# Scratch buffers of the FFN weight preparation share slots with later tiles, and a set-up block adds a 16-bit-plane DMA transpose of fp32 data

A Trainium2 kernel in Tile, reviewed for correctness before it was run.

## The reference

~~~python
import numpy as np
import jax
import jax.numpy as jnp
def _softmax(x, axis=-1):
    return jax.nn.softmax(x, axis=axis)
def _gelu(x):
    return jax.nn.gelu(x, approximate=True)
def _silu(x):
    return jax.nn.silu(x)
def _sigmoid(x):
    return jax.nn.sigmoid(x)
def _layernorm(x, axis=-1, eps=1e-05):
    m = jnp.mean(x, axis=axis, keepdims=True)
    v = jnp.var(x, axis=axis, keepdims=True)
    return (x - m) / jnp.sqrt(v + eps)
def _scatter_add(tgt, idx, src, axis=0):
    return tgt.at[idx].add(src)
def _segment_sum(src, seg, n):
    return jax.ops.segment_sum(src, seg, n)
kernel_name = 'mk_seq_preln_d1_jaxref_r8_a25073'
def setup_inputs(seed: int=0):
    np.random.seed(seed)
    _w = jnp.asarray
    def _L0_attn_setup():
        import jax, jax.numpy as jnp
        import numpy as np
        N_HEADS = 16
        N_KV_HEADS = 4
        HEAD_DIM = 128
        D_MODEL = 256
        SINK = 4
        WINDOW = 32
        B, T = (2, 256)
        def _sink_window_mask(t: int) -> jnp.ndarray:
            pos = jnp.arange(t)
            q = pos[:, None]
            k = pos[None, :]
            return (k <= q) & ((k < SINK) | (k >= q - WINDOW + 1))
        def _masked_softmax(scores: jnp.ndarray, mask: jnp.ndarray) -> jnp.ndarray:
            floor = jnp.finfo(scores.dtype).min
            ms = jnp.where(mask, scores, floor)
            row_max = jnp.max(ms, axis=-1, keepdims=True)
            row_max = jnp.where(jnp.isfinite(row_max), row_max, jnp.zeros_like(row_max))
            ex = jnp.exp(ms - row_max) * mask.astype(scores.dtype)
            denom = jnp.maximum(jnp.sum(ex, axis=-1, keepdims=True), 1e-09)
            return ex / denom
        key = jax.random.key(seed)
        k0, k1, k2, k3, k4 = jax.random.split(key, 5)
        s = 1.0 / np.sqrt(D_MODEL)
        return {'x': jax.random.normal(k0, (B, T, D_MODEL), dtype=jnp.float32), 'wq': jax.random.normal(k1, (N_HEADS * HEAD_DIM, D_MODEL), dtype=jnp.float32) * s, 'wk': jax.random.normal(k2, (N_KV_HEADS * HEAD_DIM, D_MODEL), dtype=jnp.float32) * s, 'wv': jax.random.normal(k3, (N_KV_HEADS * HEAD_DIM, D_MODEL), dtype=jnp.float32) * s, 'wo': jax.random.normal(k4, (D_MODEL, N_HEADS * HEAD_DIM), dtype=jnp.float32) * s}
    _L0_attn_in = _L0_attn_setup()
    def _L0_ffn_setup():
        import jax, jax.numpy as jnp
        import numpy as np
        QMAX = 127.0
        QMIN = -128.0
        key = jax.random.key(seed)
        k1, k2, k3 = jax.random.split(key, 3)
        B, N, D, O = (4, 512, 256, 256)
        x = jax.random.normal(k1, (B, N, D), dtype=jnp.float32)
        weight = jax.random.normal(k2, (O, D), dtype=jnp.float32)
        bias = jax.random.normal(k3, (O,), dtype=jnp.float32)
        return {'x': x, 'weight': weight, 'bias': bias}
    _L0_ffn_in = _L0_ffn_setup()
    _d = {'L0_attn_x': _L0_attn_in['x'], 'L0_attn_wq': _L0_attn_in['wq'], 'L0_attn_wk': _L0_attn_in['wk'], 'L0_attn_wv': _L0_attn_in['wv'], 'L0_attn_wo': _L0_attn_in['wo'], 'L0_ffn_weight': _L0_ffn_in['weight'], 'L0_ffn_bias': _L0_ffn_in['bias']}
    _x0 = _d['L0_attn_x']
    _d['L0_attn_x'] = jax.random.normal(jax.random.fold_in(jax.random.key(seed), 1), (16, 256, 256), dtype=_x0.dtype)
    del _x0
    return _d
def reference(L0_attn_x, L0_attn_wq, L0_attn_wk, L0_attn_wv, L0_attn_wo, L0_ffn_weight, L0_ffn_bias):
    def _L0_attn_ref(x, wq, wk, wv, wo):
        import jax, jax.numpy as jnp
        import numpy as np
        N_HEADS = 16
        N_KV_HEADS = 4
        HEAD_DIM = 128
        D_MODEL = 256
        SINK = 4
        WINDOW = 32
        B, T = (2, 256)
        def _sink_window_mask(t: int) -> jnp.ndarray:
            pos = jnp.arange(t)
            q = pos[:, None]
            k = pos[None, :]
            return (k <= q) & ((k < SINK) | (k >= q - WINDOW + 1))
        def _masked_softmax(scores: jnp.ndarray, mask: jnp.ndarray) -> jnp.ndarray:
            floor = jnp.finfo(scores.dtype).min
            ms = jnp.where(mask, scores, floor)
            row_max = jnp.max(ms, axis=-1, keepdims=True)
            row_max = jnp.where(jnp.isfinite(row_max), row_max, jnp.zeros_like(row_max))
            ex = jnp.exp(ms - row_max) * mask.astype(scores.dtype)
            denom = jnp.maximum(jnp.sum(ex, axis=-1, keepdims=True), 1e-09)
            return ex / denom
        b, t, _ = x.shape
        group = N_HEADS // N_KV_HEADS
        q = (x @ wq.T).reshape(b, t, N_HEADS, HEAD_DIM).transpose(0, 2, 1, 3)
        k = (x @ wk.T).reshape(b, t, N_KV_HEADS, HEAD_DIM).transpose(0, 2, 1, 3)
        v = (x @ wv.T).reshape(b, t, N_KV_HEADS, HEAD_DIM).transpose(0, 2, 1, 3)
        k_full = jnp.repeat(k, group, axis=1)
        v_full = jnp.repeat(v, group, axis=1)
        scores = jnp.einsum('bhtd,bhsd->bhts', q, k_full) / np.sqrt(HEAD_DIM)
        mask = _sink_window_mask(t)[None, None, :, :]
        attn = _masked_softmax(scores.astype(jnp.float32), mask).astype(x.dtype)
        out = jnp.einsum('bhts,bhsd->bhtd', attn, v_full)
        out = out.transpose(0, 2, 1, 3).reshape(b, t, N_HEADS * HEAD_DIM)
        return out @ wo.T
    def _L0_ffn_ref(x, weight, bias):
        import jax, jax.numpy as jnp
        import numpy as np
        QMAX = 127.0
        QMIN = -128.0
        w_max = jnp.clip(jnp.max(jnp.abs(weight), axis=1, keepdims=True), 1e-08, None)
        w_scale = w_max / QMAX
        w_q = jnp.clip(jnp.round(weight / w_scale), QMIN, QMAX).astype(jnp.int8)
        w_scale = w_scale.squeeze(1).astype(jnp.float32)
        x_max = jnp.max(jnp.abs(x), axis=2, keepdims=True)
        x_scale = jnp.maximum(x_max / QMAX, 1e-12)
        x_q = jnp.clip(jnp.round(x / x_scale), QMIN, QMAX).astype(jnp.int8)
        acc = jnp.einsum('bnd,od->bno', x_q.astype(jnp.int32), w_q.astype(jnp.int32))
        y = acc.astype(jnp.float32) * x_scale.astype(jnp.float32) * w_scale[None, None, :]
        y = y + bias
        return y.astype(x.dtype)
    x = L0_attn_x
    x = x + _L0_attn_ref(_layernorm(x, axis=-1), L0_attn_wq, L0_attn_wk, L0_attn_wv, L0_attn_wo)
    x = x + _L0_ffn_ref(_layernorm(x, axis=-1), L0_ffn_weight, L0_ffn_bias)
    return x
_drawn_inputs = setup_inputs
def setup_inputs(seed=0):
    import zlib
    import numpy as np
    out = dict(_drawn_inputs(seed))
    spreads = {}
    factors = {}
    for name, (base, spread) in spreads.items():
        noise = np.random.default_rng([zlib.crc32(name.encode()), seed]).standard_normal(out[name].shape)
        drawn = base * np.exp(spread * noise) if base else spread * noise
        out[name] = jnp.asarray(drawn.astype(out[name].dtype))
    for name, factor in factors.items():
        out[name] = (out[name] * factor).astype(out[name].dtype)
    return out
~~~

## The kernel before

This version passed the check below.

~~~python
import math
from contextlib import ExitStack
import concourse.bass as bass
import concourse.tile as tile
from concourse import mybir
from concourse._compat import with_exitstack
from concourse.masks import make_identity
FP = mybir.dt.float32
BF = mybir.dt.bfloat16
AF = mybir.ActivationFunctionType
ALU = mybir.AluOpType
AX = mybir.AxisListType
NEG = -3.0e38
MAGIC = 12582912.0
LN_EPS = 1e-5
def in_written_order(tc):
    last = {}
    for ins in tc.nc.cur_bb.bb.instructions:
        if ins.engine in last:
            tc.add_manual_dep(
                ins, last[ins.engine].name,
                mybir.DependencyInfo(mybir.DependencyClass.NoSync, mybir.DependencyReason.DATA),
                reason="written order",
            )
        last[ins.engine] = ins
@with_exitstack
def kernel_body(
    ctx: ExitStack,
    tc: tile.TileContext,
    x: bass.AP,
    wqT: bass.AP,
    wkT: bass.AP,
    wvT: bass.AP,
    woT: bass.AP,
    wf: bass.AP,
    bias: bass.AP,
    out: bass.AP,
):
    nc = tc.nc
    pe, dve, act, pool, sp = nc.tensor, nc.vector, nc.scalar, nc.gpsimd, nc.sync
    B, T, DM = x.shape
    P = 128
    D = 128
    H = wqT.shape[1] // D
    G = wkT.shape[1] // D
    HG = H // G
    NC = DM // P
    NT = T // P
    SINK, WIN = 4, 32
    assert T == 2 * P and DM == 2 * P and HG == 4
    QB = 32
    NBLK = P // QB
    SB = T // QB
    NK = SINK + 2 * QB
    assert WIN == QB and HG * QB == P
    SCALE = 1.0 / math.sqrt(D)
    const = ctx.enter_context(tc.tile_pool(name="const", bufs=1))
    xp = ctx.enter_context(tc.tile_pool(name="xp", bufs=4))
    p1 = ctx.enter_context(tc.tile_pool(name="p1", bufs=1))
    p2 = ctx.enter_context(tc.tile_pool(name="p2", bufs=2))
    p3 = ctx.enter_context(tc.tile_pool(name="p3", bufs=3))
    ps_s = ctx.enter_context(tc.tile_pool(name="ps_s", bufs=1, space=bass.MemoryType.PSUM))
    ps_t = ctx.enter_context(tc.tile_pool(name="ps_t", bufs=1, space=bass.MemoryType.PSUM))
    ps_y = ctx.enter_context(tc.tile_pool(name="ps_y", bufs=1, space=bass.MemoryType.PSUM))
    ps_q = ctx.enter_context(tc.tile_pool(name="ps_q", bufs=1, space=bass.MemoryType.PSUM))
    ps_m = ctx.enter_context(tc.tile_pool(name="ps_m", bufs=2, space=bass.MemoryType.PSUM))
    x_v = x.rearrange("n (t p) d -> n p t d", p=P)
    out_v = out.rearrange("n (t p) d -> n p t d", p=P)
    xts = {}
    def load_x(n):
        if n < B:
            xts[n] = xp.tile([P, NT, DM], FP, tag="x", name=f"x_{n}")
            sp.dma_start(xts[n], x_v[n])
    xts[0] = xp.tile([P, NT, DM], FP, tag="x", name="x_0")
    for t in range(NT):
        sp.dma_start(xts[0][:, t], x_v[0, :, t])
    wv_sb = const.tile([P, NC, G * D], FP, name="wv_sb")
    sp.dma_start(wv_sb, wvT.rearrange("(c p) n -> p c n", p=P))
    wk_sb = const.tile([P, NC, G * D], FP, name="wk_sb")
    sp.dma_start(wk_sb, wkT.rearrange("(c p) n -> p c n", p=P))
    wq_sb = const.tile([P, NC, H * D], FP, name="wq_sb")
    wqT_v = wqT.rearrange("(c p) n -> p c n", p=P)
    for g in range(G):
        sl = slice(g * HG * D, (g + 1) * HG * D)
        sp.dma_start(wq_sb[:, :, sl], wqT_v[:, :, sl])
    load_x(1)
    wo_sb = const.tile([P, H, DM], FP, name="wo_sb")
    wf_sb = p1.tile([P, NC, DM], FP, name="wf_sb")
    bias_bc = const.tile([P, DM], FP, name="bias_bc")
    def other_loads():
        woT_v = woT.rearrange("(h p) n -> p h n", p=P)
        for g in range(G):
            sp.dma_start(wo_sb[:, g * HG : (g + 1) * HG, :], woT_v[:, g * HG : (g + 1) * HG, :])
        sp.dma_start(wf_sb, wf.rearrange("(c p) d -> p c d", p=P))
        sp.dma_start(bias_bc, bias.partition_broadcast(P))
    ident = const.tile([P, P], FP, name="ident")
    make_identity(nc, ident)
    ident16 = const.tile([P, P], BF, name="ident16")
    ones = const.tile([P, P], FP, name="ones")
    masks = const.tile([P, NT, NBLK, NK], FP, name="masks")
    half = const.tile([P, NT], FP, name="half")
    pool.memset(half, -0.5)
    root = const.tile([P, 1], FP, name="root")
    pool.memset(root, 0.5)
    floor = const.tile([P, NBLK], FP, name="floor")
    pool.memset(floor, 1e-9)
    magic = const.tile([P, 1], FP, name="magic")
    pool.memset(magic, MAGIC)
    def keep(ap, base, cm, step):
        pool.affine_select(
            out=ap, in_=ap, compare_op=ALU.is_ge, fill=NEG, base=base,
            pattern=[[step, ap.shape[1]]], channel_multiplier=cm,
        )
    def mask_steps():
        def build(b):
            pool.memset(masks[:, 0, b, :], 0.0)
            if b < 2:
                pool.memset(masks[:, 0, b, 0:SINK], NEG)
            if b == 0:
                pool.memset(masks[:, 0, b, SINK : SINK + QB], NEG)
            for h in range(HG):
                m = masks[h * QB : (h + 1) * QB, 0, b, :]
                keep(m[:, SINK:], QB, 1, -1)
                if b == 1:
                    keep(m[:, 2 * SINK :], SINK - 1, -1, 1)
                elif b == 2:
                    keep(m[:, SINK:], -1, -1, 1)
        def others():
            like = masks[:, 0, 2:3, :]
            pool.tensor_copy(masks[:, 0, 3:, :], like)
            pool.tensor_copy(masks[:, 1], like.to_broadcast([P, NBLK, NK]))
            pool.tensor_copy(ident16, ident)
            pool.memset(ones, 1.0)
        return [lambda b=b: build(b) for b in (2, 0, 1)] + [others]
    def statistics(src, tiles, tag, eng=pool):
        st = p2.tile([P, NT, nc.vector.BN_STATS_DIM], FP, tag="st", name=f"st_{tag}")
        mv = p3.tile([P, NT, nc.vector.BN_AGGR_DIM], FP, tag="mv", name=f"mv_{tag}")
        for j in tiles:
            dve.bn_stats(st[:, j, :], src[:, j, :])
        for j in tiles:
            dve.bn_aggr(mv[:, j, :], st[:, j, :])
        js = slice(tiles[0], tiles[-1] + 1)
        eng.tensor_scalar(mv[:, js, 1], mv[:, js, 1], LN_EPS, None, ALU.add)
        pool.tensor_tensor(mv[:, js, 1], mv[:, js, 1], half[:, js], ALU.pow)
        return mv
    def standardise(dst, src, mv, tiles):
        for j in tiles:
            dve.tensor_scalar(dst[:, j, :], src[:, j, :], mv[:, j, 0:1], mv[:, j, 1:2], ALU.subtract, ALU.mult)
    wqfT = const.tile([P, NC, DM], BF, name="wqfT")
    wsc_bc = const.tile([P, DM], FP, name="wsc_bc")
    def ffn_weight_steps():
        ws = p1.tile([P, NC], FP, name="ws")
        wq16 = p1.tile([P, NC, DM], BF, name="wq16")
        diag = p1.tile([P, NC, P], FP, name="diag")
        wr = p1.tile([P, NC], FP, name="wr")
        def scales():
            dve.tensor_reduce(ws, wf_sb, AX.X, ALU.max, apply_absolute_value=True)
            dve.tensor_scalar(ws, ws, 1e-8, 1.0 / 127.0, ALU.max, ALU.mult)
            dve.reciprocal(wr, ws)
        def quantise():
            for c in range(NC):
                dve.tensor_scalar(wf_sb[:, c, :], wf_sb[:, c, :], wr[:, c : c + 1], MAGIC, ALU.mult, ALU.add)
            pool.tensor_scalar(wf_sb, wf_sb, MAGIC + 127.0, MAGIC - 128.0, ALU.min, ALU.max)
        def diagonals():
            for c in range(NC):
                dve.tensor_scalar_mul(diag[:, c, :], ident, ws[:, c : c + 1])
        def narrow():
            dve.tensor_scalar_add(wq16, wf_sb, -MAGIC)
        def turn():
            for c in range(NC):
                pt = ps_m.tile([P, NC, P], BF, tag="m", name=f"wt_{c}")
                for o in range(NC):
                    pe.transpose(pt[:, o, :], wq16[:, o, c * P : (c + 1) * P], ident16)
                act.copy(wqfT[:, c, :], pt.rearrange("p o n -> p (o n)"))
        def spread_scales():
            pw = ps_m.tile([P, DM], FP, tag="m", name="pw")
            for c in range(NC):
                pe.matmul(pw[:, c * P : (c + 1) * P], ones, diag[:, c, :], start=True, stop=True)
            act.copy(wsc_bc, pw)
        return [scales, quantise, diagonals, narrow, turn, spread_scales]
    REGION = {2: (0, 0), 6: (0, 1), 1: (0, 2), 7: (0, 3), 4: (1, 0), 5: (1, 1), 3: (1, 2)}
    def y_banks(name):
        return [ps_y.tile([P, NBLK, P], FP, tag=f"y{k}", name=f"{name}_{k}") for k in range(2)]
    def region(p, i):
        return p[REGION[i][0]][:, REGION[i][1]]
    def fast_queries(n, h=0):
        return n > 0 and (n, h) != (B - 1, H - 2)
    def fast_output(n):
        return 0 < n < B - 1
    def left_sums(s, a11, a12, a21, a22):
        pool.tensor_add(s[0], a21, a22)
        pool.tensor_sub(s[1], s[0], a11)
        pool.tensor_sub(s[2], a11, a21)
        pool.tensor_sub(s[3], a12, s[1])
    def right_sums(t, b11, b12, b21, b22):
        pool.tensor_sub(t[0], b12, b11)
        pool.tensor_sub(t[1], b22, t[0])
        pool.tensor_sub(t[2], b22, b12)
        pool.tensor_sub(t[3], b21, t[1])
    def products(p, factors, order=(1, 2, 6, 7, 4, 5, 3)):
        a, sa, b, sb = factors
        pairs = {
            1: (a[0][0], b[0][0]), 2: (a[0][1], b[1][0]), 6: (sa[1], sb[1]), 7: (sa[2], sb[2]),
            4: (a[1][1], sb[3]), 5: (sa[0], sb[0]), 3: (sa[3], b[1][1]),
        }
        for i in order:
            yield region(p, i), *pairs[i]
    SMALL_FIRST = (4, 5, 3, 1, 2, 6, 7)
    turn_of = [0]
    def q_bank(other, name):
        return ps_q.tile([P, NBLK, P], FP, tag=f"q{turn_of[0] ^ other}", name=name)
    def banks_of_chunk(name):
        p = [ps_m.tile([P, NBLK, P], FP, tag="m", name=f"{name}_0"), q_bank(0, f"{name}_1")]
        turn_of[0] ^= 1
        return p
    def combine(eng, p, p1, c11_u, v, c12, c21_c22):
        u = c11_u[:, 1]
        def like(x, to):
            return x if to.ndim == x.ndim else x.rearrange("p ... (k i) -> p ... k i", i=to.shape[-1])
        def two(x, to):
            return like(x.unsqueeze(1).to_broadcast([P, 2, D]), to)
        eng.tensor_add(c11_u, like(p[0][:, 0:2], c11_u), two(p1, c11_u))
        eng.tensor_add(v, like(region(p, 7), v), u)
        eng.tensor_add(c21_c22, like(p[1][:, 0:2], c21_c22), v.unsqueeze(1).to_broadcast(c21_c22.shape))
        eng.tensor_add(c12, like(region(p, 5), c12), u)
        eng.tensor_add(c12, like(region(p, 3), c12), c12)
    class Products:
        def __init__(self, p, tag, to):
            self.p, self.tag, self.to, self.p1 = p, tag, to, None
        def first(self):
            self.p1 = p3.tile([P, D], FP, tag="p1", name=f"p1_{self.tag}")
            act.copy(self.p1, region(self.p, 1))
        def both_banks(self):
            copies = [p2.tile([P, 4 - j, P], FP, tag=f"b{j}", name=f"b{j}_{self.tag}") for j in range(2)]
            for k in (1, 0):
                act.copy(copies[k], self.p[k][:, 0 : 4 - k])
            self.p = copies
            self.p1 = region(self.p, 1)
        def combine(self, eng):
            combine(eng, self.p, self.p1, *self.to)
    xns, xnT, qt, kt, vw, xn_sums, mvs = {}, {}, {}, {}, {}, {}, {}
    wq_sums = const.tile([P, G, 4, 2, D], FP, name="wq_sums")
    keys_late = {}
    wk_sums = const.tile([P, 4, 2, D], FP, name="wk_sums")
    wv_sums = const.tile([P, 4, 2, D], FP, name="wv_sums")
    def weight_sums(w, sums):
        w = w.rearrange("p c (j e d) -> p c j e d", j=2, e=2)
        left_sums([sums[:, i] for i in range(4)], *(w[:, c, :, e] for e in range(2) for c in range(NC)))
    def factors(n, w, sums, pair):
        a = [[w[:, c, (2 * pair + e) * D : (2 * pair + e + 1) * D] for c in range(NC)] for e in range(2)]
        return (
            a, [sums[:, i, pair % 2] for i in range(4)],
            xn_blocks(n), [xn_sums[n][:, i] for i in range(4)],
        )
    def xn_blocks(n):
        return [[xnT[n][:, c, j * P : (j + 1) * P] for j in range(NT)] for c in range(NC)]
    def norm_steps(n):
        def stats():
            mvs[n] = statistics(xts[n], range(NT), f"a{n}")
        def norm():
            xns[n] = p1.tile([P, NT, DM], FP, tag="xn", name=f"xn_{n}")
            standardise(xns[n], xts[n], mvs.pop(n), range(NT))
        return [stats, norm]
    def turned(n):
        xnT[n] = p2.tile([P, NC, T], FP, tag="xnT", name=f"xnT_{n}")
        pt = ps_m.tile([P, NC, T], FP, tag="m", name=f"xt_{n}")
        for c in range(NC):
            for j in range(NT):
                pe.transpose(pt[:, c, j * P : (j + 1) * P], xns[n][:, j, c * P : (c + 1) * P], ident)
        dve.tensor_copy(xnT[n], pt)
        if fast_queries(n):
            xn_sums[n] = p2.tile([P, 4, P], FP, tag="xs4", name=f"xs4_{n}")
            b = xn_blocks(n)
            right_sums([xn_sums[n][:, i] for i in range(4)], *b[0], *b[1])
    def first_sequence():
        n = 0
        mv = [statistics(xts[n], [j], f"a{n}_{j}", dve) for j in range(NT)]
        xns[n] = p1.tile([P, NT, DM], FP, tag="xn", name=f"xn_{n}")
        xnT[n] = p2.tile([P, NC, T], FP, tag="xnT", name=f"xnT_{n}")
        for j in range(NT):
            standardise(xns[n], xts[n], mv[j], [j])
        for j in range(NT):
            pt = ps_m.tile([P, NC, P], FP, tag="m", name=f"xt_{n}_{j}")
            for c in range(NC):
                pe.transpose(pt[:, c], xns[n][:, j, c * P : (c + 1) * P], ident)
            (act.copy, dve.tensor_copy)[j](xnT[n][:, :, j * P : (j + 1) * P], pt)
    def keys_to(n, g, kb):
        k = p2.tile([P, 2, SB, NK], FP, tag="kt", name=f"kt_{n}_{g}")
        for e in range(2):
            kt[n, g + e] = k[:, e]
        dve.tensor_copy(k[:, :, :, SINK + QB :], kb)
        dve.tensor_copy(k[:, :, 1:, SINK : SINK + QB], kb[:, :, 0 : SB - 1, :])
        act.copy(k[:, :, 0, SINK : SINK + QB], kb[:, :, 0, :])
        act.copy(k[:, :, :, 0:SINK], kb[:, :, 0, 0:SINK].unsqueeze(2).to_broadcast([P, 2, SB, SINK]))
    def values_to(w, v, tiles):
        if 0 in tiles:
            sp.dma_start(w[0:SINK], v[0:SINK, 0].unsqueeze(1).to_broadcast([SINK, SB, 2 * D]))
            sp.dma_start(w[SINK : SINK + QB, 0, :], v[0:QB, 0])
            sp.dma_start(w[SINK : SINK + QB, NBLK, :], v[P - QB : P, 0])
        for t in tiles:
            sp.dma_start(w[SINK + QB : NK, t * NBLK, :], v[0:QB, t])
            for k in range(1, NBLK):
                sp.dma_start(w[SINK:NK, t * NBLK + k, :], v[(k - 1) * QB : (k + 1) * QB, t])
    def plain_keys(n, g):
        pk = ps_m.tile([P, 2, T], FP, tag="m", name=f"pk_{n}_{g}")
        for e in range(2):
            for c in range(NC):
                pe.matmul(
                    pk[:, e, :], wk_sb[:, c, (g + e) * D : (g + e + 1) * D], xnT[n][:, c, :],
                    start=(c == 0), stop=(c == NC - 1),
                )
        return lambda: keys_to(n, g, pk.rearrange("p e (k i) -> p e k i", i=QB))
    def plain_values(n, t):
        pv = ps_m.tile([P, G * D], FP, tag="m", name=f"pv_{n}_{t}")
        for c in range(NC):
            pe.matmul(
                pv, xnT[n][:, c, t * P : (t + 1) * P], wv_sb[:, c, :],
                start=(c == 0), stop=(c == NC - 1),
            )
        def rest():
            v = p2.tile([P, 3, 2, D], FP, tag="vt", name=f"vt_{n}_{t}")
            act.copy(v[:, 0:2].rearrange("p j e d -> p (j e d)"), pv)
            for p in range(2):
                if t == 0:
                    vw[n, p] = p3.tile([NK, SB, 2 * D], FP, tag="vw", name=f"vw_{n}_{p}")
                plain_values_to(vw[n, p], v[:, p].rearrange("p e d -> p (e d)"), t)
        return rest
    def plain_values_to(w, v, t):
        if t == 0:
            sp.dma_start(w[0:SINK], v[0:SINK].unsqueeze(1).to_broadcast([SINK, SB, 2 * D]))
            sp.dma_start(w[SINK : SINK + QB, 0, :], v[0:QB])
            sp.dma_start(w[SINK : SINK + QB, NBLK, :], v[P - QB : P])
        sp.dma_start(w[SINK + QB : NK, t * NBLK, :], v[0:QB])
        for k in range(1, NBLK):
            sp.dma_start(w[SINK:NK, t * NBLK + k, :], v[(k - 1) * QB : (k + 1) * QB])
    def keys(n, pair):
        p = banks_of_chunk(f"pk_{n}_{pair}")
        for to, left, right in products(p, factors(n, wk_sb, wk_sums, pair), SMALL_FIRST):
            pe.matmul(to, left, right, start=True, stop=True)
        k = p1.tile([P, 2, 3, D], FP, tag="ktmp", name=f"ktmp_{n}_{pair}")
        kb = k[:, :, 0:2].rearrange("p e j (k i) -> p e (j k) i", i=QB)
        rest = lambda: keys_to(n, 2 * pair, kb)
        keys_late[rest] = 1 + pair
        return Products(p, f"k_{n}_{pair}", (k[:, 0, 0:3:2], k[:, 1, 2], k[:, 0, 1], k[:, 1, 0:2])), rest
    def values(n, pair):
        p = banks_of_chunk(f"pv_{n}_{pair}")
        for to, left, right in products(p, factors(n, wv_sb, wv_sums, pair), SMALL_FIRST):
            pe.matmul(to, right, left, start=True, stop=True)
        v = p2.tile([P, 3, 2, D], FP, tag="vt", name=f"vt_{n}_{pair}")
        w = vw[n, pair] = p3.tile([NK, SB, 2 * D], FP, tag="vw", name=f"vw_{n}_{pair}")
        return Products(p, f"v_{n}_{pair}", (v[:, 0:3:2, 0], v[:, 2, 1], v[:, 1, 0], v[:, 0:2, 1])), (
            lambda: values_to(w, v.rearrange("p j e d -> p j (e d)"), range(NT))
        )
    def queries(n, h):
        g, hh = divmod(h, HG)
        if hh == 0:
            qt[n, g] = p2.tile([P, NT + 1, NBLK, HG, QB], FP, tag="qt", name=f"qt_{n}_{g}")
        q = qt[n, g]
        if fast_queries(n, h):
            p = [q_bank(k, f"pq_{n}_{h}_{k}") for k in range(2)]
            for to, left, right in products(p, factors(n, wq_sb, wq_sums[:, g], h // 2)):
                pe.matmul(to, left, right, start=True, stop=True)
            return Products(
                p, f"q_{n}_{h}", (q[:, 0:3:2, :, hh], q[:, 2, :, hh + 1], q[:, 1, :, hh], q[:, 0:2, :, hh + 1])
            )
        if hh == 0:
            pq = q_bank(0, f"pq_{n}_{h}")
            pq = pq.rearrange("p (e j) i -> p e (j i)", e=2)
        else:
            pq = ps_m.tile([P, 2, T], FP, tag="m", name=f"pq_{n}_{h}")
        for e in range(2):
            for c in range(NC):
                pe.matmul(
                    pq[:, e], wq_sb[:, c, (h + e) * D : (h + e + 1) * D], xnT[n][:, c, :],
                    start=(c == 0), stop=(c == NC - 1),
                )
        to = q[:, 0:NT, :, hh : hh + 2, :].rearrange("p t k h i -> p h (t k) i")
        return lambda: act.copy(to, pq.rearrange("p h (k i) -> p h k i", i=QB))
    ss, ads, oTs, pys, o_sums = {}, {}, {}, {}, {}
    wo_sums = const.tile([P, 4, H // 2, D], FP, name="wo_sums")
    def scores_and_turned(u, w):
        if u:
            n, g, t = u
            pss = ps_s.tile([P, NBLK, NK], FP, tag="s", name=f"pss_{n}_{g}_{t}")
        if w:
            sw = ss.pop(w)
            ptd = ps_t.tile([NK, NBLK * P], FP, tag="t", name=f"ptd_{w[0]}_{w[1]}_{w[2]}")
        for k in range(NBLK):
            if u:
                pe.matmul(
                    pss[:, k, :], qt[n, g][:, t, k].rearrange("p h i -> p (h i)"),
                    kt[n, g][:, t * NBLK + k, :], start=True, stop=True,
                )
            if w:
                pe.transpose(ptd[:, k * P : (k + 1) * P], sw[:, k, :], ident)
        if w:
            ad = ads[w] = p2.tile([NK, NBLK * P], FP, tag="ad", name=f"ad_{w[0]}_{w[1]}_{w[2]}")
            act.copy(ad, ptd)
        if u:
            s = ss[u] = p3.tile([P, NBLK, NK], FP, tag="sc", name=f"s_{n}_{g}_{t}")
            dve.scalar_tensor_tensor(s, pss, SCALE, masks[:, t], ALU.mult, ALU.add)
            nmax = p3.tile([P, NBLK], FP, tag="nmax", name=f"nmax_{n}_{g}_{t}")
            dve.tensor_reduce(nmax, s, AX.X, ALU.max, negate=True)
        return nmax if u else None
    def exponentials(n, g, t, nmax):
        s = ss[n, g, t]
        sm = p3.tile([P, NBLK], FP, tag="sm", name=f"sm_{n}_{g}_{t}")
        for k in range(NBLK):
            act.activation(
                s[:, k, :], s[:, k, :], AF.Exp, bias=nmax[:, k : k + 1], scale=1.0,
                accum_out=sm[:, k : k + 1],
            )
        return sm
    def normalised(n, g, t, sm):
        dve.tensor_tensor(sm, sm, floor, ALU.max)
        dve.reciprocal(sm, sm)
        s = ss[n, g, t]
        dve.tensor_mul(s, s, sm.unsqueeze(2).to_broadcast([P, NBLK, NK]))
    def times_values(n, g, t):
        ad = ads.pop((n, g, t))
        po = ps_m.tile([P, NBLK, HG, QB], FP, tag="m", name=f"po_{n}_{g}_{t}")
        for k in range(NBLK):
            pe.matmul(
                po[:, k].rearrange("p h i -> p (h i)"), vw[n, g // 2][:, t * NBLK + k, g % 2 * D : (g % 2 + 1) * D],
                ad[:, k * P : (k + 1) * P], start=True, stop=True,
            )
        def rest():
            if t == 0:
                oTs[n, g] = p2.tile([P, NT, HG, P], FP, tag="oT", name=f"oT_{n}_{g}")
            o = oTs[n, g]
            step = HG // 2 if (n, g, t) == units[-1] else HG
            for h in range(0, HG, step):
                hs = slice(h, h + step)
                act.copy(o[:, t, hs].rearrange("p h (k i) -> p k h i", i=QB), po[:, :, hs])
            if t == 1 and fast_output(n):
                s = o_sums[n, g] = p2.tile([P, 4, 2, P], FP, tag="os", name=f"os_{n}_{g}")
                left_sums([s[:, i] for i in range(4)], *(o[:, j, p : p + 2] for j in range(NT) for p in (0, 2)))
        return rest
    def wo_half(g, p, half):
        h = g * HG + 2 * p
        return wo_sb[:, h : h + 2, half * D : (half + 1) * D]
    def output_weight_sums(g):
        t = [wo_sums[:, i, 2 * g : 2 * g + 2] for i in range(4)]
        right_sums(t, *(wo_half(g, p, half) for p in range(2) for half in range(2)))
    def projected(n, g, t, heads=range(HG)):
        if (g, t, heads[0]) == (0, 0, 0):
            pys[n] = y_banks(f"py_{n}")
        py, o = pys[n][t][:, 0:2].rearrange("p i d -> p (i d)"), oTs[n, g]
        last = n == B - 1
        if last and g == heads[0] == 0:
            pe.matmul(py, ident, xts[n][:, t, :], start=True, stop=False)
        for hh in heads:
            h = g * HG + hh
            pe.matmul(py, o[:, t, hh, :], wo_sb[:, h, :], start=(h == 0 and not last), stop=(h == H - 1))
        if g == G - 1 and not last:
            return lambda: dve.tensor_add(xts[n][:, t, :], xts[n][:, t, :], py)
    def projected_fast(n, g, part):
        if (g, part) == (0, 0):
            pys[n] = y_banks(f"py_{n}")
        py, o, s = pys[n], oTs[n, g], o_sums[n, g]
        t = [wo_sums[:, i, 2 * g : 2 * g + 2] for i in range(4)]
        for i, left, right in (
            ((1, o[:, 0, 0:2], wo_half(g, 0, 0)), (2, o[:, 0, 2:4], wo_half(g, 1, 0)), (4, o[:, 1, 2:4], t[3])),
            ((6, s[:, 1], t[1]), (7, s[:, 2], t[2]), (5, s[:, 0], t[0]), (3, s[:, 3], wo_half(g, 1, 1))),
        )[part]:
            for e in range(2):
                pe.matmul(
                    region(py, i), left[:, e], right[:, e],
                    start=(g == 0 and e == 0 and i in (1, 4)), stop=(g == G - 1 and e == 1 and i in (7, 3)),
                )
        if (g, part) == (G - 1, 1):
            f = p1.tile([P, 6, D], FP, tag="pc", name=f"pc_{n}")
            sums = Products(py, f"y_{n}", (f[:, 0:5:4], f[:, 5], f[:, 1], f[:, 2:4]))
            def rest():
                sums.first()
                sums.combine(dve)
                xt = xts[n].rearrange("p t (i d) -> p (t i) d", d=D)
                pool.tensor_add(xt, xt, f[:, 0:4])
            return rest
    def ffn_steps(n):
        xt = xts[n]
        tiles, tag = range(NT), f"{n}"
        h = p1.tile([P, NT, DM], FP, tag="h", name=f"h_{tag}")
        h16 = p1.tile([P, NT, DM], BF, tag="h16", name=f"h16_{tag}")
        xs = p2.tile([P, NT], FP, tag="xs", name=f"xs_{tag}")
        hT = p1.tile([P, NT, NC, P], BF, tag="hT", name=f"hT_{tag}")
        y = p1.tile([P, NT, DM], FP, tag="yo", name=f"y_{tag}")
        got = []
        def stats():
            got.append(statistics(xt, tiles, f"f{tag}"))
        def norm():
            standardise(h, xt, got[0], tiles)
            dve.tensor_reduce(xs, h, AX.X, ALU.max, apply_absolute_value=True)
            dve.tensor_scalar(xs, xs, 1.0 / 127.0, 1e-12, ALU.mult, ALU.max)
            pool.tensor_add(xt, xt, bias_bc.unsqueeze(1).to_broadcast([P, NT, DM]))
        def quantise():
            xr = p2.tile([P, NT], FP, tag="xr", name=f"xr_{tag}")
            dve.reciprocal(xr, xs)
            for j in tiles:
                dve.scalar_tensor_tensor(
                    h[:, j, :], h[:, j, :], xr[:, j : j + 1], magic.to_broadcast([P, DM]), ALU.mult, ALU.add
                )
            pool.tensor_scalar(h, h, MAGIC + 127.0, MAGIC - 128.0, ALU.min, ALU.max)
            pool.tensor_scalar(h16, h, MAGIC, None, ALU.subtract)
        def turn():
            sp.dma_start_transpose(
                hT.rearrange("p j c t -> p (j c) t"), h16.rearrange("p j d -> p (j d)")
            )
        def linear():
            pa = ps_m.tile([P, NT, DM], FP, tag="m", name=f"pa_{tag}")
            for j in tiles:
                for c in range(NC):
                    pe.matmul(
                        pa[:, j, :], hT[:, j, c], wqfT[:, c, :],
                        start=(c == 0), stop=(c == NC - 1),
                    )
            for j in tiles:
                dve.scalar_tensor_tensor(y[:, j, :], pa[:, j, :], xs[:, j : j + 1], wsc_bc, ALU.mult, ALU.mult)
            pool.tensor_add(y, y, xt)
            sp.dma_start(out_v[n], y)
        return [stats, norm, quantise, turn, linear]
    def last_steps(j):
        n, tag = B - 1, f"last_{j}"
        py = pys[n][j][:, 0:2].rearrange("p i d -> p (i d)")
        d = p1.tile([P, 2, 3, D], FP, tag="ktmp", name=f"d_{tag}")[:, 0, 0:2].rearrange("p i d -> p (i d)")
        x2 = p1.tile([P, 6, D], FP, tag="pc", name=f"x2_{tag}")[:, 0:2].rearrange("p i d -> p (i d)")
        y = p1.tile([P, NT, DM], FP, tag="xn", name=f"y_{tag}")[:, 0]
        mv = p2.tile([P, nc.vector.BN_AGGR_DIM], FP, tag="mv2", name=f"mv_{tag}")
        top, by, xs, least = (p2.tile([P, 1], FP, tag=k, name=f"{k}_{tag}") for k in ("top", "by", "xs1", "least"))
        hT = p1.tile([P, NT, NC, P], BF, tag="hT", name=f"hT_{tag}")[:, 0]
        def stats():
            st = p2.tile([P, nc.vector.BN_STATS_DIM], FP, tag="st2", name=f"st_{tag}")
            dve.bn_stats(st, py)
            dve.bn_aggr(mv, st)
            pool.tensor_scalar(least, mv[:, 1:2], LN_EPS, 1e-24, ALU.add, ALU.mult)
            pool.tensor_tensor(least, least, root, ALU.pow)
            pool.tensor_scalar(mv[:, 1:2], mv[:, 1:2], LN_EPS, None, ALU.add)
            pool.tensor_tensor(mv[:, 1:2], mv[:, 1:2], half[:, 0:1], ALU.pow)
            dve.tensor_scalar(d, py, mv[:, 0:1], None, ALU.subtract)
            dve.tensor_reduce(top, d, AX.X, ALU.max, apply_absolute_value=True)
            act.copy(x2, py)
        def quantise():
            dve.tensor_scalar(top, top, 1.0 / 127.0, least, ALU.mult, ALU.max)
            dve.reciprocal(by, top)
            pool.tensor_mul(xs, top, mv[:, 1:2])
            pool.tensor_add(x2, x2, bias_bc)
            for c in range(NC):
                k = d[:, c * P : (c + 1) * P]
                dve.tensor_scalar(k, k, by, MAGIC, ALU.mult, ALU.add)
                dve.tensor_scalar(k, k, MAGIC + 127.0, MAGIC - 128.0, ALU.min, ALU.max)
        def turn():
            for c in range(NC):
                pt = (ps_s, ps_t)[c].tile([P, P], FP, tag="st"[c], name=f"ht_{tag}_{c}")
                pe.transpose(pt, d[:, c * P : (c + 1) * P], ident)
                dve.tensor_scalar(hT[:, c], pt, MAGIC, None, ALU.subtract)
        def linear():
            pa = ps_m.tile([P, DM], FP, tag="m", name=f"pa_{tag}")
            for c in range(NC):
                pe.matmul(pa, hT[:, c], wqfT[:, c, :], start=(c == 0), stop=(c == NC - 1))
            dve.scalar_tensor_tensor(y, pa, xs, wsc_bc, ALU.mult, ALU.mult)
            dve.tensor_add(y, y, x2)
            sp.dma_start(out_v[n, :, j], y)
        return [stats, quantise, turn, linear]
    units = [(n, g, t) for n in range(B) for g in range(G) for t in range(NT)]
    units[-3], units[-2] = units[-2], units[-3]
    PER = G * NT
    LAST = ((3, 3), (4, 5), (5, 5), (6, 6), (6, 7), (7, 7), (8, 8), (9, 9))
    chunks, early, asked, shares, small = {}, {}, {}, {}, {}
    def at(slot, f, what=small):
        what.setdefault(slot, []).append(f)
    for n in range(B):
        q = (-3, -2, -1, 0, 1, 2, 3, 4)
        if n == 0:
            q = (-1, -1, 0, 0, 1, 1, 2, 4)
            for slot, f in (
                (-1, lambda: plain_values(0, 0)), (-1, lambda: plain_keys(0, 0)),
                (0, lambda: plain_values(0, 1)), (2, lambda: plain_keys(0, 2)),
            ):
                at(slot, f, early)
        else:
            for slot, f, pair in ((-5, values, 0), (-3, keys, 0), (-1, keys, 1), (1, values, 1)):
                at(n * PER + slot, lambda f=f, n=n, pair=pair: f(n, pair), chunks)
        for slot, h in zip(q, range(0, H, 2)):
            at(n * PER + slot, (n, h), asked)
    for n in range(1, B):
        first = n * PER - 9
        for slot, f in zip((first, first + 1), (0, 1)):
            at(max(slot, f), lambda n=n, f=f: norm_steps(n)[f]())
        at(max(first + 2, 2), lambda n=n: turned(n))
        at(max(first - 5, 0), lambda n=n: n > 1 and load_x(n))
    for i, (n, g, t) in enumerate(units):
        if n == 0:
            at(i + 3, lambda u=(n, g, t): projected(*u), shares)
        elif n == B - 1:
            for slot, heads in zip(LAST[i % PER], ((0, 1), (2, 3))):
                at(slot + i - i % PER, lambda u=(n, g, t, heads): projected(*u), shares)
        elif t == 1:
            for part in range(2):
                at(i + 2 + part, lambda u=(n, g, part): projected_fast(*u), shares)
    at(0, lambda: weight_sums(wv_sb, wv_sums))
    at(1, lambda: weight_sums(wk_sb, wk_sums))
    for g in range(G):
        at((2, 3, 4, 6)[g], lambda g=g: weight_sums(wq_sb[:, :, g * HG * D : (g + 1) * HG * D], wq_sums[:, g]))
        at(7 + g, lambda g=g: output_weight_sums(g))
    at(0, other_loads)
    for slot, f in zip((3, 4, 7, 8, 10, 11), ffn_weight_steps()):
        at(slot, f)
    steps = {}
    for n in range(B - 1):
        done = (n + 1) * PER + 2
        for k, slot in enumerate((1, 2, 3, 4, 5)):
            def step(n=n, k=k):
                if k == 0:
                    steps[n] = ffn_steps(n)
                steps[n][k]()
            at(done + slot, step)
    warm = ps_m.tile([P, P], FP, tag="m", name="warm")
    for _ in range(17):
        pe.transpose(warm, ident, ident)
    junk = const.tile([P, NT], FP, name="junk")
    act.copy(junk, half)
    first_sequence()
    for f in mask_steps():
        f()
    for f in early.pop(-1):
        f()()
    for u in asked.pop(-1):
        queries(*u)()
    for f in early[0]:
        f()()
    def get(i):
        return units[i] if 0 <= i < len(units) else None
    waiting, later = None, {}
    for i in range(len(units) + 2):
        u, w = get(i), get(i - 1)
        chunk = chunks.pop(i, [None])[0]
        nmax = scores_and_turned(u, w)
        if waiting:
            waiting.first()
        shared = shares.pop(i, [])
        combined = []
        for k, f in enumerate(shared):
            combined.append(f())
            if i > len(units) and k == 0:
                tail[3]()
        if u:
            sm = exponentials(*u, nmax)
        if waiting:
            waiting.combine(dve)
        waiting = None
        rests = [f() for f in early.pop(i, []) if i]
        if not shared or i >= (B - 1) * PER:
            rests += [queries(n, h) for n, h in asked.get(i, []) if not fast_queries(n, h)]
            asked[i] = [u for u in asked.get(i, []) if fast_queries(*u)]
        values_out = times_values(*w) if w else None
        if chunk:
            chunk, chunk_rest = chunk()
            chunk.both_banks()
        for f in rests:
            f()
        if u:
            normalised(*u, sm)
        if w:
            values_out()
        for f in later.pop(i, []):
            f()
        for n, h in asked.pop(i, []):
            f = queries(n, h)
            if fast_queries(n, h):
                waiting = f
            else:
                f()
        if chunk:
            chunk.combine(pool)
            if chunk_rest in keys_late:
                at(i + keys_late[chunk_rest], chunk_rest, later)
            else:
                chunk_rest()
        for f in combined:
            if f:
                f()
        if i == len(units) - 1:
            tail = last_steps(0)
            for f in tail[:2]:
                f()
        for f in small.pop(i, []):
            f()
        if i == len(units):
            tail[2]()
    for f in last_steps(1):
        f()
    in_written_order(tc)
def kernel(
    L0_attn_x, L0_attn_wq, L0_attn_wk, L0_attn_wv, L0_attn_wo, L0_ffn_weight, L0_ffn_bias
):
    import numpy as np
    import concourse.bacc as bacc
    from concourse.bass_utils import run_bass_kernel_spmd
    ins = {
        "x": L0_attn_x,
        "wqT": np.asarray(L0_attn_wq).T,
        "wkT": np.asarray(L0_attn_wk).T,
        "wvT": np.asarray(L0_attn_wv).T,
        "woT": np.asarray(L0_attn_wo).T,
        "wf": L0_ffn_weight,
        "bias": L0_ffn_bias,
    }
    nc = bacc.Bacc("TRN2", target_bir_lowering=False, num_devices=1)
    arrays, args = {}, []
    for name, a in ins.items():
        a = np.ascontiguousarray(a)
        arrays[f"in_{name}_dram"] = a
        args.append(
            nc.dram_tensor(f"in_{name}_dram", a.shape, mybir.dt.from_np(a.dtype), kind="ExternalInput").ap()
        )
    args.append(nc.dram_tensor("out_dram", L0_attn_x.shape, FP, kind="ExternalOutput").ap())
    with tile.TileContext(nc) as tc:
        kernel_body(tc, *args)
    r = run_bass_kernel_spmd(nc, [arrays], core_ids=[0])
    return r.results[0]["out_dram"]
~~~

## The change

The FFN weight buffers `wf_sb`, `wq16` and `diag` are used only while the weights are prepared, so they move into the slots of the `yo`, `h16` and `pc` tiles, which are needed later. The freed SBUF holds a set-up block that tries an fp32 transpose by DMA. It splits a score-shaped tile into low and high 16-bit planes on ScalarE, interleaves the planes over partitions by DMA, and transposes them as 2-byte data so that the halves meet again as fp32. The attention and FFN results are computed as before.

~~~diff
--- before.py
+++ after.py
@@ -84,9 +84,9 @@
         sl = slice(g * HG * D, (g + 1) * HG * D)
         sp.dma_start(wq_sb[:, :, sl], wqT_v[:, :, sl])
     load_x(1)
     wo_sb = const.tile([P, H, DM], FP, name="wo_sb")
-    wf_sb = p1.tile([P, NC, DM], FP, name="wf_sb")
+    wf_sb = p1.tile([P, NC, DM], FP, tag="yo", name="wf_sb")
     bias_bc = const.tile([P, DM], FP, name="bias_bc")
     def other_loads():
         woT_v = woT.rearrange("(h p) n -> p h n", p=P)
         for g in range(G):
@@ -149,10 +149,10 @@
     wqfT = const.tile([P, NC, DM], BF, name="wqfT")
     wsc_bc = const.tile([P, DM], FP, name="wsc_bc")
     def ffn_weight_steps():
         ws = p1.tile([P, NC], FP, name="ws")
-        wq16 = p1.tile([P, NC, DM], BF, name="wq16")
-        diag = p1.tile([P, NC, P], FP, name="diag")
+        wq16 = p1.tile([P, NC, DM], BF, tag="h16", name="wq16")
+        diag = p1.tile([P, 6, D], FP, tag="pc", name="diag")[:, 0:NC]
         wr = p1.tile([P, NC], FP, name="wr")
         def scales():
             dve.tensor_reduce(ws, wf_sb, AX.X, ALU.max, apply_absolute_value=True)
             dve.tensor_scalar(ws, ws, 1e-8, 1.0 / 127.0, ALU.max, ALU.mult)
@@ -613,8 +613,17 @@
                 if k == 0:
                     steps[n] = ffn_steps(n)
                 steps[n][k]()
             at(done + slot, step)
+    pl = [const.tile([P, 2, NBLK, P], mybir.dt.uint16, name=f"pl_{k}") for k in range(1)]
+    dve.memset(pl[0], 0)
+    sx = const.tile([P, NBLK, NK], FP, name="sx")
+    dve.memset(sx, 1.5)
+    act.copy(pl[0][:, :, :, 0:NK].rearrange("p h b k -> p b k h"), sx.bitcast(mybir.dt.uint16).rearrange("p b (k h) -> p b k h", h=2))
+    zz = const.tile([P, 2, NBLK, P], mybir.dt.uint16, name="zz")
+    [sp.dma_start(zz[h::2, a].rearrange("p b k -> p (b k)"), pl[0][a*64:(a+1)*64, h].rearrange("p b k -> p (b k)")) for h in range(2) for a in range(2)]
+    adx = const.tile([P, 2, NBLK, 64], FP, name="adx")
+    sp.dma_start_transpose(adx.bitcast(mybir.dt.uint16).rearrange("p a b c -> p (a b) c"), zz.rearrange("p a b c -> p (a b c)"))
     warm = ps_m.tile([P, P], FP, tag="m", name="warm")
     for _ in range(17):
         pe.transpose(warm, ident, ident)
     junk = const.tile([P, NT], FP, name="junk")
~~~

## The check

The check is the build for the chip, then a run in the instruction-level simulator with its race detector on. The run must end, and the outputs must be finite and agree with the reference within bounds. The ways it can end:

A. it passes
B. a data race: two accesses to the same memory (SBUF, PSUM or DRAM) that nothing orders, a PSUM bank conflict among them
C. a semaphore race: a wait that different increments can meet, or an increment or clear that is not ordered with a wait and can change what the wait sees
D. deadlock or hang: instructions wait on each other for ever, whether the build finds the cycle, the simulator stops, or the run times out
E. NaN or inf turns up in an output or on the way
F. wrong values: finite, but they differ from the reference by more than the check allows
G. a read of memory that was never written or still holds another tile's data, or an access out of bounds
H. the build refuses the kernel: no space, an operand or instruction that the hardware rules do not allow, or a check of the builder such as low-precision accumulation
I. the chip stops the program with an error

## The review, before the run

**Shared slots (p1, bufs=1).** Each old tile's last access must come before the new tile's first write. The weight steps run at slots `(3, 4, 7, 8, 10, 11)`. The FFN steps of sequence 0 run at `done + 1..5` with done = 10, so at slots 11 to 15.
- `yo`: `wf_sb` is loaded at slot 0 and last read by `narrow` at slot 8. `y` is first written in `linear` at slot 15.
- `h16`: `wq16` is written at slot 8 and read by the PE transposes of `turn` at slot 10. `h16` is first written at slot 13.
- `pc`: `diag` is written at slot 7 and read by `spread_scales` at slot 11. Sequence 0 uses `projected`, which has no `pc` tile. The first `f` tile comes from unit 15, part 1, at slot 18.

Every slot wait therefore points backwards in written order. The edges of `in_written_order` cannot close a cycle with them. Sizes match: 2048 and 1024 bytes are unchanged, and `diag` takes the `[P, 6, D]` shape and uses `[:, 0:NC]`.

**SBUF space.** Bytes per partition, with tiles padded to 32 bytes:
- const 88608, xp 8192, p2 63616 and p3 29664.
- p1 falls from 18496 to 14400.
- The new const tiles are 2048 (`pl_0`) + 1088 (`sx`) + 2048 (`zz`) + 2048 (`adx`) = 7232.

The total goes from 208576 to 211712. The Trainium skill's SBUF page leaves about 208 KiB, or 212992 bytes, after the descriptor scratch. It fits with about 1.2 KiB to spare. Without the shared slots it would not fit. PSUM is untouched at eight banks.

**New block, in order.**
- `dve.memset(pl[0], 0)` covers the whole tile, so the columns from 68 to 127 are initialised. `sx` is fully written.
- The ACT copy reads `sx` as uint16, `[P, 4, 68, 2]`, and writes the same shape with steps 128, 1 and 512. That is three free dimensions, as in existing ACT copies. The halves of 1.5 are 0x0000 and 0x3FC0, both exact through fp32.
- The four DMAs write `zz[h::2, a]`. `0::2` and `1::2` each give 64 partitions, and `a` picks one half of the row. Both sides are `[64, 512]`. Together they cover all of `zz`, so the transpose reads nothing unwritten.
- The transpose takes `[128, 1024]` to `[128, 8, 128]`, the same form as the working `hT`/`h16` call at twice the width. `adx.bitcast` turns the last 64 into 128.
- Tile orders memset, copy, DMAs and transpose through the tiles. All transposes are issued from SP, so there is one transposing stream. `adx` is never read, so no output depends on it.

**Hang.** SP waits for the ACT copy, which waits only for two DVE memsets at the front. No PE or Pool work feeds the block, and later SP loads are merely delayed.

**Numerics.** The real data path keeps the same operations, order and dtypes. No NaN pattern is produced in the new tiles.

**Least trusted place.** The block uses three forms new to this kernel:
- A DMA whose partition dimension steps by two. The skill's one-row rule for dim 0 is for compute engines; for DMA it says only that the partition comes from dim 0, and here it does.
- A size-changing `bitcast` of a tile.
- A uint16 DMA transpose. The skill's DMA page lists the dtype as 2-byte (bf16, fp16). A check by element size accepts uint16; a check by dtype name would refuse it.

The thin SBUF margin adds a little to the same risk. A lesser one is the overlap analysis of the interleaved partition writes: if the tracker and the detector judged them differently, a race could be reported.

Chances: A 77%, B 3%, C 0.5%, D 1.5%, E 0.5%, F 1%, G 2%, H 14%, I 0.5%.

Forecast: A

## The result

The version passed the check.

## An earlier try

An earlier version of this change deadlocked:

~~~text
DeadlockException: Deadlock detected!
Tile x_2_467 (needed by I-468, InstDMACopy from kernel.py::73) is waiting for a slot of tag 'x' of pool 'xp' (bufs=2); all of that tag's slots are held by x_0_85, x_1_97.
Tile pq_1_6_0_844 (needed by I-846, InstMatmult from kernel.py::362) is waiting for a slot of tag 'q1' of pool 'ps_q' (bufs=1); all of that tag's slots are held by pq_1_4_0_775.
If the tiles on a line above must be live at the same time, raise bufs= for their tag or give some of them another tag.
  line 726, in kernel: with tile.TileContext(nc) as tc:
~~~

From that version to this one:

~~~diff
--- before.py
+++ after.py
@@ -55,7 +55,7 @@
     assert WIN == QB and HG * QB == P
     SCALE = 1.0 / math.sqrt(D)
     const = ctx.enter_context(tc.tile_pool(name="const", bufs=1))
-    xp = ctx.enter_context(tc.tile_pool(name="xp", bufs=2))
+    xp = ctx.enter_context(tc.tile_pool(name="xp", bufs=4))
     p1 = ctx.enter_context(tc.tile_pool(name="p1", bufs=1))
     p2 = ctx.enter_context(tc.tile_pool(name="p2", bufs=2))
     p3 = ctx.enter_context(tc.tile_pool(name="p3", bufs=3))
@@ -85,7 +85,7 @@
         sp.dma_start(wq_sb[:, :, sl], wqT_v[:, :, sl])
     load_x(1)
     wo_sb = const.tile([P, H, DM], FP, name="wo_sb")
-    wf_sb = p1.tile([P, NC, DM], FP, name="wf_sb")
+    wf_sb = p1.tile([P, NC, DM], FP, tag="yo", name="wf_sb")
     bias_bc = const.tile([P, DM], FP, name="bias_bc")
     def other_loads():
         woT_v = woT.rearrange("(h p) n -> p h n", p=P)
@@ -150,8 +150,8 @@
     wsc_bc = const.tile([P, DM], FP, name="wsc_bc")
     def ffn_weight_steps():
         ws = p1.tile([P, NC], FP, name="ws")
-        wq16 = p1.tile([P, NC, DM], BF, name="wq16")
-        diag = p1.tile([P, NC, P], FP, name="diag")
+        wq16 = p1.tile([P, NC, DM], BF, tag="h16", name="wq16")
+        diag = p1.tile([P, 6, D], FP, tag="pc", name="diag")[:, 0:NC]
         wr = p1.tile([P, NC], FP, name="wr")
         def scales():
             dve.tensor_reduce(ws, wf_sb, AX.X, ALU.max, apply_absolute_value=True)
@@ -620,7 +620,7 @@
     dve.memset(sx, 1.5)
     act.copy(pl[0][:, :, :, 0:NK].rearrange("p h b k -> p b k h"), sx.bitcast(mybir.dt.uint16).rearrange("p b (k h) -> p b k h", h=2))
     zz = const.tile([P, 2, NBLK, P], mybir.dt.uint16, name="zz")
-    [sp.dma_start(zz[:, a].rearrange("(r h) b k -> r h (b k)", h=2), pl[0][a*64:(a+1)*64].rearrange("r h b k -> r h (b k)")) for a in range(2)]
+    [sp.dma_start(zz[h::2, a].rearrange("p b k -> p (b k)"), pl[0][a*64:(a+1)*64, h].rearrange("p b k -> p (b k)")) for h in range(2) for a in range(2)]
     adx = const.tile([P, 2, NBLK, 64], FP, name="adx")
     sp.dma_start_transpose(adx.bitcast(mybir.dt.uint16).rearrange("p a b c -> p (a b) c"), zz.rearrange("p a b c -> p (a b c)"))
     warm = ps_m.tile([P, P], FP, tag="m", name="warm")
~~~

## Which parts matter

Each of these was run through the same check:

- the change without its part at lines 88 to 88 (from `wf_sb = p1.tile([P, NC, DM], FP, name="wf_sb")`) of the kernel before: was refused by the build ("ValueError: Not enough space for pool "p3" with 28.96875 kb per partition, max_allocated=0 in MemoryType.SB. There was 28.0625 kb per partition left /   Pool allocated at kernel.py:61 /   line 727, in kernel: kernel_body(tc, *args)")
- the change without its part at lines 153 to 154 (from `wq16 = p1.tile([P, NC, DM], BF, name="wq16")`) of the kernel before: was refused by the build ("ValueError: Not enough space for pool "p3" with 28.96875 kb per partition, max_allocated=0 in MemoryType.SB. There was 28.0625 kb per partition left /   Pool allocated at kernel.py:61 /   line 727, in kernel: kernel_body(tc, *args)")
- the change without its part at lines 617 to 617 (from `warm = ps_m.tile([P, P], FP, tag="m", name="warm")`) of the kernel before: passed the check

## Why

**Slots of pool `p1` (`bufs=1`).** Each weight buffer must finish before the next tile of its tag is first written. The weight steps run at `(3, 4, 7, 8, 10, 11)`. The FFN steps of sequence 0 run at slots 11 to 15.
- `yo`: `wf_sb` is last read at slot 8 by `dve.tensor_scalar_add(wq16, wf_sb, -MAGIC)`; `y` is first written at slot 15.
- `h16`: `wq16` is last read at slot 10 by the transposes of `turn`; `h16` is first written at slot 13.
- `pc`: `diag` is last read at slot 11 by `spread_scales`; the tile `f` of sequence 1 comes at slot 18.

Each wait looks back in written order, so the edges of `in_written_order` agree with it. Moving `turn` in `ffn_weight_steps` past slot 13 would put the holder's release behind the waiter (not run).

**The earlier deadlock.** There `xp` had two slots. The load of `x_2` is written at slot 2, and `stats` for sequence 2 reads `x_2` on DVE at slot 7. The holder `x_0` still needs the DVE adds of `projected` at slots 9 and 10, and later the FFN steps up to slot 15. In code order the waiter comes first and the holder's release later.

The load waits for `x_0`, DVE stands at `bn_stats` of `x_2`, and the adds that would help release `x_0` stand behind it. The second line of the message follows from this. The bank of `pq_1_4_0` is filled at slot 7 and freed by `waiting.combine(dve)` at slot 8, which is also behind that `bn_stats`. The matmul of `pq_1_6_0` comes after it.

With `bufs=4`, `x_n` is loaded at slot 8n−14 and `x_{n-4}` is last read at slot 8n−17, three slots earlier. With three slots, the last read of `x_{n-3}` would be at 8n−9, after the load (not run).

**Space.** Each sequence tile takes 2 × 256 × 4 = 2048 bytes per partition, so going back from two slots to four costs 4096 bytes. The shared tags return 2048 + 1024 + 1024 = 4096.

The runs with a part left out show how tight this is. Without either sharing part, `p3` needs 28.96875 kb and finds 28.0625 kb, a shortfall of 928 bytes. Each part is worth 2048 bytes, so the full version fits with 1120 to spare. Both parts are needed while the new block is present.

**The new block.** The memset, the ScalarE copy, the four DMAs and the transpose are chained through `pl[0]` and `zz`, and Tile orders them. `dve.memset(pl[0], 0)` covers columns 68 to 127, which the copy of width `NK` leaves alone. Without it the DMAs would read bytes never written (not run).

The four DMAs cover both partition parities and both halves of each row, so `zz` is complete before the transpose. All DMA transposes are issued from SP.

The earlier form of these DMAs stepped partitions in a second dimension: `zz[:, a].rearrange("(r h) b k -> r h (b k)", h=2)`. The Trainium skill's "DMA: Bandwidth & Descriptors" says such a pattern builds but mis-addresses, because partitions come from dim 0 only. The present `zz[h::2, a]` steps them in dim 0. The earlier version stopped at the deadlock, so no run shows what its DMAs would have done.

**Not settled.** `adx` is never read, and the change without the block's inserted lines also passes. The check therefore shows that the block builds and runs cleanly, not that the planes meet again as fp32 1.5.

## On a chip

The pass does not show that a uint16 DMA transpose runs and gives the right bytes on a chip: the Trainium skill's "DMA: Bandwidth & Descriptors" lists the type as 2-byte (bf16, fp16), and the code never reads `adx`. Nothing shown covers a chip run of a DMA destination that steps two partitions in dim 0.

## The review in hindsight

The forecast was right. The deciding step was the slot count for the three shared tags: "Every slot wait therefore points backwards in written order." It compared last reads at slots 8, 10 and 11 with first writes at slots 15, 13 and 18, and those numbers hold.

The space account was the other deciding step. Its figure of 29664 bytes for `p3` equals the 28.96875 kb in the build message.

There is one small flaw. The review put the margin at "about 1.2 KiB" (1280 bytes by its own totals). The refused builds imply 1120 bytes, so its margin was 160 bytes too large; they do not show whether its sum or the limit of 212992 bytes it assumed was off. It also said only that the block would not fit without the shared slots; the runs show that losing either sharing part alone is enough for refusal.

The places it trusted least, the stepped partition write, the tile `bitcast` and the uint16 transpose, were all accepted. Its remark that `adx` is never read marks exactly what the pass does not prove.

## What to carry to other kernels

When scratch tiles move into the tag of later tiles with `bufs=1` and each engine is held to written order, list the last access of each old tile and the first write of the next one in written order, and check that the first comes earlier, so that the slot wait points backwards. Do the same for input buffers when `bufs` is cut: a prefetch written before the release of its slot deadlocks if an in-order engine waits on that prefetch ahead of work that the release needs. Add up bytes per partition for every pool as well, since here one part worth 2048 bytes decided whether the kernel built. A pass does not show that the values in a tile that no output reads are right.
